# A change to a kernel

A Trainium2 kernel in Tile. Each change is traced through the code before it is run; then its result is given, and at the end why.

## The inputs

The reference program's inputs, by name, type and shape:

~~~text
x: float32 [1250, 1024]
src: int32 [40000]
dst: int32 [40000]
L0_gnn_W: float32 [1024, 1024]
L0_gnn_b: float32 [1024]
L0_ffn_Wq: float32 [16, 1024, 64]
L0_ffn_Wk: float32 [16, 1024, 64]
L0_ffn_Wv: float32 [16, 8, 1024, 64]
L0_ffn_Wo: float32 [16, 8, 64, 1024]
L0_ffn_Wsel_v: float32 [16, 8, 1024]
L0_ffn_Wsel_o: float32 [16, 8, 1024]
L0_ffn_ln1_g: float32 [1024]
L0_ffn_ln1_b: float32 [1024]
L0_ffn_ln2_g: float32 [1024]
L0_ffn_ln2_b: float32 [1024]
L0_ffn_W1: float32 [1024, 512]
L0_ffn_b1: float32 [512]
L0_ffn_W2: float32 [512, 1024]
L0_ffn_b2: float32 [1024]
~~~

## The kernel

This version passes the check below. Parts that the changes do not touch are left out, as marked.

~~~python
# ... lines 1 to 4 stand in the diff
from concourse import bass_isa, mybir
from concourse._compat import with_exitstack
from concourse.masks import make_identity
F32 = mybir.dt.float32
F32R = mybir.dt.float32r
F16 = mybir.dt.float16
BF16 = mybir.dt.bfloat16
I32 = mybir.dt.int32
AF = mybir.ActivationFunctionType
ALU = mybir.AluOpType
AX = mybir.AxisListType
PSUM = bass.MemoryType.PSUM
DRAM = bass.MemoryType.DRAM
N = 1250
E = 40000
D = 1024
H = 16
HD = 64
NX = 8
# ... lines 24 to 26 left out
P = 128
NT = 10
KT = 125
NZ = 4
CUT = NZ * KT
ND = D // P
# ... lines 33 to 48 stand in the diff
        lo, hi = (E * b / NT for b in (t, t + 1))
        more = [5.5 * (E * (b / NT) * (1 - b / NT)) ** 0.5 for b in (t, t + 1)]
        first = max(0, int((lo - more[0]) // P))
        last = min(NG - 1, int((hi + more[1]) // P))
        for g in range(first, last + 1):
            tiles[g].append(t)
    return tiles
@with_exitstack
def gnn_ffn_kernel(
# ... lines 58 to 75 left out
    b2: bass.AP,
    cos: bass.AP,
    sin: bass.AP,
    out: bass.AP,
):
    nc = tc.nc
    dram = ctx.enter_context(tc.tile_pool(name="dram", bufs=1, space=DRAM))
# ... lines 83 to 89 stand in the diff
    g_d = dram.tile([P, N], F32, name="g_d")
    big_d = [dram.tile([KT, N], F32, name=f"big_d{t}") for t in range(NT)]
    base = ctx.enter_context(tc.tile_pool(name="base", bufs=1))
    small = ctx.enter_context(tc.tile_pool(name="small", bufs=4))
    ident = base.tile([P, P], F32, name="ident")
    make_identity(nc, ident)
    eps = base.tile([P, 1], F32, name="eps")
    nc.vector.memset(eps, EPS)
    gate_v = base.tile([P, NT, P], F32, name="gate_v")
    raws = ctx.enter_context(tc.tile_pool(name="raws", bufs=2))
    ring = [(ctx.enter_context(tc.tile_pool(name="ring0", bufs=2)), 2)]
    turn = [0]
    def weights(block, lo_engine=None):
        k = turn[0]
        turn[0] = (k + 1) % sum(n for _, n in ring)
        for pool, n in ring:
            if k < n:
                break
            k -= n
        raw = raws.tile([P, D], F32, name="w_raw")
        nc.sync.dma_start(raw, block)
        hi = pool.tile([P, D], F32R, name="w_hi")
        nc.scalar.copy(hi, raw)
        lo = pool.tile([P, D], F32R, name="w_lo")
        (lo_engine or nc.gpsimd).tensor_tensor(lo, raw, hi.bitcast(F32), ALU.subtract)
        return hi, lo
    def grow(pool, n):
        ring.append((pool, n))
        turn[0] = 0
    def dot(p, lhs, rhs, start, stop):
# ... lines 120 to 136 stand in the diff
            for k in range(4):
                d0 = (4 * half + k) * P
                nc.tensor.transpose(p[:, k, :], y[:, d0 : d0 + P], ident[:KT, :KT])
            to = (slice(None), slice(4 * half, 4 * half + 4), slice(c0, c0 + KT))
            nc.scalar.copy(hi[to], p)
            nc.vector.tensor_tensor(lo[to], p, hi[to].bitcast(F32), ALU.subtract)
    def broadcast_row(pool, row, name):
        b = pool.tile([P, D], F32, name=name)
        nc.sync.dma_start(b, bass.AP(tensor=row.tensor, offset=row.offset, ap=[[0, P], [1, D]]))
        return b
    with ExitStack() as gctx:
        gpool = gctx.enter_context(tc.tile_pool(name="gpool", bufs=1))
        stream = gctx.enter_context(tc.tile_pool(name="stream", bufs=2))
# ... lines 150 to 175 stand in the diff
                        nc.sync.dma_start(ei[full : full + 1, :rest], node[full * ES :][None, :])
                    nc.sync.dma_start(ei[:full], node[: full * ES].rearrange("(s e) -> s e", e=ES))
                    nc.vector.tensor_copy(ef, ei)
# ... lines 179 to 190 stand in the diff
                    nc.vector.scalar_tensor_tensor(rcol, over, -float(FW), row if k == 1 else rcol,
# ... lines 192 to 203 stand in the diff
                b2r = bpool.tile([64, D], F32R, name="b2r")
                nc.scalar.copy(b2r, both)
                nc.vector.tensor_tensor(b2r[32:], both[32:], b2r[32:].bitcast(F32), ALU.subtract)
                ones2 = bpool.tile([64, P], F32, name="ones2")
# ... lines 208 to 237 stand in the diff
                    xt = xpool.tile([P, D], F32, name="xt")
# ... lines 239 to 278 stand in the diff
            for t in range(NT):
                for c in range(NT):
                    nc.tensor.matmul(pd[:, t : t + 1], lhsT=at16[:, c, KT * t : KT * (t + 1)], rhs=ones16[:KT],
                                     start=(c == 0), stop=(c == NT - 1))
            deg = bpool.tile([KT, NT], F32, name="deg")
            nc.vector.tensor_copy(deg, pd)
            nc.scalar.activation(ds[:KT], deg, AF.Sqrt)
# ... lines 286 to 294 left out
            nc.vector.tensor_scalar(bad, pt, float(E + N), None, op0=ALU.not_equal)
            nc.vector.tensor_copy(bad_i, bad)
        flag = nc.values_load(bad_i[0:1, 0:1], min_val=0, max_val=1)
        with tc.If(flag > 0):
            with tc.tile_pool(name="fpool", bufs=1) as fb, \
                    tc.tile_pool(name="fps", bufs=1, space=PSUM) as ps:
                ones_f = fb.tile([P, 1], F32, name="ones_f")
# ... lines 302 to 309 stand in the diff
                    nc.gpsimd.memset(cnt, 0.0)
                    nc.vector.tensor_copy(cnt[:, KT * t : KT * (t + 1)], ident[:KT, :KT])
                    with tc.For_i(0, SC) as s:
                        pa = ps.tile([KT, 3 * 512], F32, name="pa")
                        for g in range(G):
                            is_c = fb.tile([P, KT], F16, name="f_c", bufs=2)
                            nc.vector.tensor_scalar(is_c, iota[:, KT * t : KT * (t + 1)],
                                                    col3[:, bass.ds(s, 1), g], None, op0=ALU.is_equal)
                            is_r = fb.tile([P, N], F16, name="f_r", bufs=2)
# ... lines 319 to 337 left out
                nc.scalar.activation(ds[:KT], pd, AF.Sqrt)
                nc.vector.reciprocal(ds[:KT], ds[:KT])
                for t in range(NT):
                    p = ps.tile([KT, D], F32, name="fpx")
                    for c in range(NT):
# ... lines 343 to 350 stand in the diff
                                             start=(c == 0), stop=(c == NT - 1))
                    xt = fb.tile([KT, D], F32, name="fxt")
                    nc.sync.dma_start(xt, x[KT * t : KT * (t + 1), :])
                    nc.vector.scalar_tensor_tensor(xt, p, ds[:KT, t : t + 1], xt, op0=ALU.mult, op1=ALU.add)
# ... lines 355 to 439 stand in the diff
        nc.sync.dma_start(sin_s, sin)
        scale = tab.tile([P, 1], F32, name="scale")
        nc.vector.memset(scale[:HD], HD**-0.5)
# ... lines 443 to 471 stand in the diff
            nc.gpsimd.dma_start(kq, kq_d[h].bitcast(F32R))
            v2 = pool.tile([KT, NT, P], F32R, name="v2")
            nc.gpsimd.dma_start(v2, v_d[h].bitcast(F32R))
            for c in range(NQ):
                c0 = min(QB * c, N - QW)
                att = pool.tile([KT, NT, QW], F32, name="att", bufs=2)
# ... lines 478 to 485 left out
                part = pool.tile([KT, QW], F32, name="part")
# ... lines 487 to 491 left out
                hi = pool.tile([KT, NT, QW], F32R, name="att_hi")
                nc.scalar.copy(hi, att)
                part = pool.tile([KT, QW], F32, name="part")
# ... lines 495 to 497 left out
                lo = pool.tile([KT, NT, QW], F32R, name="att_lo")
# ... lines 499 to 501 left out
                p = psum.tile([P, QW], F32, name="po", bufs=1)
                for k in range(NT):
                    for part in (hi, lo):
                        nc.tensor.matmul(p, lhsT=v2[:, k, :], rhs=part[:, k, :],
                                         start=(k == 0 and part is hi), stop=(k == NT - 1 and part is lo))
                o = pool.tile([HD, QW], F32, name="o", bufs=2)
                nc.scalar.copy(o, p[HD:])
                nc.vector.tensor_tensor(o, p[:HD], o, ALU.add)
                nc.vector.reciprocal(total[:HD], total[:HD])
                nc.vector.tensor_tensor(o, o, total[:HD], ALU.mult)
                j, h2 = divmod(h, 2)
# ... lines 513 to 525 stand in the diff
            for t in range(NT):
                p = bank([KT, 512])
                for d in range(ND):
                    dot(p, z_of(t, d), [part[:, 512 * (d % 2) : 512 * (d % 2 + 1)] for part in w[d // 2]],
                        d == 0, d == ND - 1)
                gate = gate_v[:KT, t, NX * h : NX * (h + 1)]
                ve = pool.tile([KT, NX, HD], F32, name="ve")
                nc.vector.tensor_tensor(ve, p.rearrange("p (e k) -> p e k", e=NX),
                                        gate[:, :, None].to_broadcast([KT, NX, HD]), ALU.mult)
                v = pool.tile([KT, HD], F32, name="v")
                nc.vector.tensor_reduce(v, ve.rearrange("p e k -> p k e"), AX.X, ALU.add)
                v2 = pool.tile([KT, P], F32R, name="v2o")
                nc.scalar.copy(v2[:, :HD], v)
# ... lines 539 to 552 stand in the diff
                w = [weights(wo[j, 4 * half_e + i]) for i in range(4)]
                for c in range(NQ):
                    o = pool.tile([P, QB], F32, name="oc", bufs=2)
                    nc.sync.dma_start(o, o_d[j][:, QB * c : QB * (c + 1)])
                    gb = pool.tile([P, 4, QB], F32, name="gb", bufs=2)
                    for h2 in range(2):
                        r = NX * (2 * j + h2) + 4 * half_e
                        g = g_d[r : r + 4, QB * c : QB * (c + 1)]
                        nc.sync.dma_start(gb[HD * h2 : HD * (h2 + 1)],
                                          bass.AP(tensor=g.tensor, offset=g.offset, ap=[[0, HD], [N, 4], [1, QB]]))
                    for i in range(2):
                        mine = slice(KT * i, KT * (i + 1))
                        nc.vector.tensor_tensor(gb[:, :, mine], gb[:, :, mine],
                                                o[:, None, mine].to_broadcast([P, 4, KT]), ALU.mult)
                        hi = pool.tile([P, 4, KT], F32R, name="go_hi", bufs=2)
                        nc.scalar.copy(hi, gb[:, :, mine])
                        lo = pool.tile([P, 4, KT], F32R, name="go_lo", bufs=2)
                        nc.vector.tensor_tensor(lo, gb[:, :, mine], hi.bitcast(F32), ALU.subtract)
                        t = 2 * c + i
                        for half in range(2):
                            cols = slice(512 * half, 512 * half + 512)
                            p = bank([KT, 512])
                            for e in range(4):
                                dot(p, [part[:, e, :] for part in (hi, lo)], [part[:, cols] for part in w[e]],
# ... lines 577 to 640 stand in the diff
    ang = inv[:, None] * np.arange(N, dtype=np.float32)[None, :]
    cos = np.ones((2, HD, N), np.float32)
    sin = np.zeros((2, HD, N), np.float32)
    for a in range(2):
        cos[:, a * half : (a + 1) * half] = np.cos(ang)
        sin[:, a * half : (a + 1) * half] = np.sin(ang) * np.float32(2 * a - 1)
# ... lines 647 to 678 left out
def program(arrays):
    import concourse.bacc as bacc
    nc = bacc.Bacc("TRN2", target_bir_lowering=False, num_devices=1)
    args = [
        nc.dram_tensor(f"in_{name}", a.shape, mybir.dt.from_np(a.dtype), kind="ExternalInput").ap()
        for name, a in arrays.items()
    ]
    args.append(nc.dram_tensor("out_0", (N, D), F32, kind="ExternalOutput").ap())
# ... lines 687 to 694 left out
~~~

## The check

Each version is built for the chip and then run in the instruction-level simulator with its race detector on. The run must end, and the outputs must be finite and agree with the reference within bounds. A version can fail by a data race, a semaphore race, a deadlock, NaN or inf, wrong values, a read of memory that it has not written, or a refusal by the build. The simulator fills memory that was never written with NaN and refuses most reads of bytes that still belong to an earlier tile. Tile gives a tile its slot at its first write; tiles of one tag take their slots in the order in which the code first writes them, while other ready work may be reordered; a deadlock over slots is found when the kernel is built.

## Change 1, to the kernel above

~~~diff
--- before.py
+++ after.py
@@ -1,4 +1,5 @@
 from contextlib import ExitStack
+from itertools import chain
 import numpy as np
 import concourse.bass as bass
 import concourse.tile as tile
@@ -33,16 +34,16 @@
 NP = H // 2
 NF = F // P
 QW = 256
+IN_A = 45
 QB = 250
 NQ = N // QB
 ES = 1024
 SC = -(-E // ES)
 G = ES // P
 NG = -(-E // P)
-NFIELD = 5
-FW = N // NFIELD
-BITS = 5
-LIMIT = float(2 ** (24 - BITS * (NFIELD - 1)))
+NFIELD = 8
+FW = -(-N // NFIELD)
+BITS = 24 // NFIELD
 def cover():
     tiles = [[] for _ in range(NG)]
     for t in range(NT):
@@ -83,7 +84,6 @@
     xres_d = [dram.tile([KT, D], F32, name=f"xres_d{t}") for t in range(NT)]
     x1_d = [dram.tile([KT, D], F32, name=f"x1_d{t}") for t in range(NT)]
     z_d = [dram.tile([KT, D], F32, name=f"z_d{t}") for t in range(NT)]
-    h_d = [dram.tile([KT, D], F32, name=f"h_d{t}") for t in range(NT)]
     kq_d = [dram.tile([P, 3, N], F32, name=f"kq_d{h}") for h in range(H)]
     v_d = [dram.tile([KT, NT, P], F32, name=f"v_d{h}") for h in range(H)]
     o_d = [dram.tile([P, N], F32, name=f"o_d{j}") for j in range(NP)]
@@ -120,17 +120,24 @@
         nc.tensor.matmul(p, lhsT=lhs[0], rhs=rhs[0], start=start, stop=False)
         nc.tensor.matmul(p, lhsT=lhs[0], rhs=rhs[1], start=False, stop=False)
         nc.tensor.matmul(p, lhsT=lhs[1], rhs=rhs[0], start=False, stop=stop)
-    def normalize(out, x):
-        st = small.tile([P, 2, 6], F32, name="st")
+    def moments(x, tag):
+        st = small.tile([P, 2, 6], F32, name="st" + tag)
         for k in range(2):
             nc.vector.bn_stats(st[:KT, k, :], x[:, 512 * k : 512 * k + 512])
-        mv = small.tile([P, 2], F32, name="mv")
+        mv = small.tile([P, 2], F32, name="mv" + tag)
         nc.vector.bn_aggr(mv[:KT], st[:KT])
-        sd = small.tile([P, 1], F32, name="sd")
+        sd = small.tile([P, 1], F32, name="sd" + tag)
         nc.scalar.activation(sd[:KT], mv[:KT, 1:2], AF.Sqrt, bias=eps[:KT])
-        rs = small.tile([P, 1], F32, name="rs")
+        rs = small.tile([P, 1], F32, name="rs" + tag)
         nc.vector.reciprocal(rs[:KT], sd[:KT])
-        nc.vector.tensor_scalar(out, x, mv[:KT, 0:1], rs[:KT], op0=ALU.subtract, op1=ALU.mult)
+        return mv[:KT, 0:1], rs[:KT]
+    def normalize(out, x, tag):
+        mean, rs = moments(x, tag)
+        nc.vector.tensor_scalar(out, x, mean, rs, op0=ALU.subtract, op1=ALU.mult)
+    def affine(out, x, scale, shift, tag):
+        mean, rs = moments(x, tag)
+        nc.vector.scalar_tensor_tensor(out, x, mean, scale, op0=ALU.subtract, op1=ALU.mult)
+        nc.vector.scalar_tensor_tensor(out, out, rs, shift, op0=ALU.mult, op1=ALU.add)
     def transposed(hi, lo, c0, y, psum_tile):
         for half in range(2):
             p = psum_tile([P, 4, KT])
@@ -150,26 +157,27 @@
         at16 = gpool.tile([KT, NT, N], BF16, name="at16")
         ds = gpool.tile([P, NT], F32, name="ds")
         bad_i = gpool.tile([1, 1], I32, name="bad_i")
+        raw_ctx = gctx.enter_context(ExitStack())
+        rawp = raw_ctx.enter_context(tc.tile_pool(name="rawp", bufs=1, side="right"))
+        h_raw = [rawp.tile([KT, D], F32, name=f"h_raw{c}") for c in range(NT)]
         ends = {}
         e_ctx = gctx.enter_context(ExitStack())
         epool = e_ctx.enter_context(tc.tile_pool(name="epool", bufs=1))
         for name in ("c", "r"):
-            ends[name] = epool.tile([P, SC * G], F32, name="et" + name)
+            ends[name] = epool.tile([P, SC * G + NT], F32, name="et" + name)
         iota = epool.tile([P, N], F16, name="iota")
         nc.gpsimd.iota(iota, pattern=[[1, N]], base=0, channel_multiplier=0,
                        allow_small_or_imprecise_dtypes=True)
-        for t in range(NT):
-            nc.scalar.dma_start(xres_d[t], x[KT * t : KT * (t + 1), :])
         with ExitStack() as bctx:
             ps = bctx.enter_context(tc.tile_pool(name="bps", bufs=1, space=PSUM))
-            xpool = bctx.enter_context(tc.tile_pool(name="xpool", bufs=3))
+            xpool = bctx.enter_context(tc.tile_pool(name="xpool", bufs=2))
             bpool = bctx.enter_context(tc.tile_pool(name="bpool", bufs=1))
             with tc.tile_pool(name="ring1t", bufs=6) as r1:
                 grow(r1, 6)
                 full = E // ES
                 rest = E - full * ES
                 for name, node in (("c", dst), ("r", src)):
-                    ef = xpool.tile([P, ES], F32, name="xt")[:SC]
+                    ef = bpool.tile([P, ES], F32, name="ef")[:SC]
                     ei = ef.bitcast(I32)
                     if rest:
                         nc.gpsimd.memset(ei, -1)
@@ -179,12 +187,14 @@
                     p = ps.tile([P, G, SC], F32, name="pe", tag="tr", bufs=1)
                     for g in range(G):
                         nc.tensor.transpose(p[:, g, :], ef[:, g * P : (g + 1) * P], ident[:SC, :SC])
-                    nc.vector.tensor_copy(ends[name].rearrange("p (s g) -> p s g", g=G),
+                    nc.vector.tensor_copy(ends[name][:, : SC * G].rearrange("p (s g) -> p s g", g=G),
                                           p.rearrange("p g s -> p s g"))
+                    nc.gpsimd.iota(ends[name][:, SC * G :], pattern=[[KT, NT]], base=0, channel_multiplier=1,
+                                   allow_small_or_imprecise_dtypes=True)
                 col, row = ends["c"], ends["r"]
-                rcol = bpool.tile([P, SC * G], F32, name="rcol")
-                rval = bpool.tile([P, SC * G], F32, name="rval")
-                over = bpool.tile([P, SC * G], F32, name="over")
+                rcol = bpool.tile([P, SC * G + NT], F32, name="rcol")
+                rval = bpool.tile([P, SC * G + NT], F32, name="rval")
+                over = bpool.tile([P, SC * G + NT], F32, name="over")
                 nc.vector.memset(rval, 1.0)
                 for k in range(1, NFIELD):
                     nc.vector.tensor_scalar(over, row, float(FW * k), None, op0=ALU.is_ge)
@@ -192,12 +202,15 @@
                                                    op0=ALU.mult, op1=ALU.add)
                     step = float(2 ** (BITS * k) - 2 ** (BITS * (k - 1)))
                     nc.vector.scalar_tensor_tensor(rval, over, step, rval, op0=ALU.mult, op1=ALU.add)
-                own = bpool.tile([P, 2], F32, name="own")
-                nc.gpsimd.iota(own, pattern=[[KT, 2]], base=0, channel_multiplier=1,
-                               allow_small_or_imprecise_dtypes=True)
+                neg_rcol = over
+                nc.vector.tensor_scalar_mul(neg_rcol, rcol, -1.0)
+                neg_rval = bpool.tile([P, SC * G + NT], F32, name="neg_rval")
+                nc.vector.tensor_scalar_mul(neg_rval, rval, -1.0)
                 ident16 = bpool.tile([P, P], BF16, name="ident16")
                 nc.vector.tensor_copy(ident16, ident)
-                both = bpool.tile([64, D], F32, name="both")
+                ones16 = bpool.tile([P, 1], BF16, name="ones16")
+                nc.vector.memset(ones16, 1.0)
+                both = bpool.tile([P, ES], F32, name="both", tag="ef")[:64, :D]
                 nc.gpsimd.memset(both, 0.0)
                 for k in (0, 32):
                     nc.sync.dma_start(both[k : k + 1], gnn_b)
@@ -208,30 +221,46 @@
                 nc.vector.memset(ones2, 1.0)
                 ones2r = bpool.tile([64, P], F32R, name="ones2r")
                 nc.vector.tensor_copy(ones2r, ones2)
-                packed = bpool.tile([KT, NT, FW], F32, name="packed")
                 tiles = cover()
                 open_ = {}
+                peak = bpool.tile([KT, NT], F32, name="peak")
+                def one_hot(g, n, on_act):
+                    is_r = bpool.tile([P, FW], BF16, name="is_r", bufs=6)
+                    if on_act:
+                        away = bpool.tile([P, FW], F16, name="away", bufs=2)
+                        nc.scalar.activation(away[:n], iota[:n, :FW], AF.Abs, bias=neg_rcol[:n, g : g + 1])
+                        nc.scalar.activation(is_r[:n], away[:n], AF.Relu, bias=rval[:n, g : g + 1],
+                                             scale=neg_rval[:n, g : g + 1])
+                    else:
+                        nc.vector.tensor_scalar(is_r[:n], iota[:n, :FW], rcol[:n, g : g + 1], rval[:n, g : g + 1],
+                                                op0=ALU.is_equal, op1=ALU.mult)
+                    return is_r[:n]
                 def count(g):
                     into = tiles[g]
                     t0, n = into[0], len(into)
                     is_c = bpool.tile([P, 2 * KT], BF16, name="is_c", bufs=6)
                     nc.vector.tensor_scalar(is_c[:, : KT * n], iota[:, KT * t0 : KT * (t0 + n)],
                                             col[:, g : g + 1], None, op0=ALU.is_equal)
-                    is_r = bpool.tile([P, FW], BF16, name="is_r", bufs=6)
-                    nc.vector.tensor_scalar(is_r, iota[:, :FW], rcol[:, g : g + 1], rval[:, g : g + 1],
-                                            op0=ALU.is_equal, op1=ALU.mult)
+                    is_r = one_hot(g, P, g % 3 == 2)
                     for i, t in enumerate(into):
                         if t not in open_:
                             open_[t] = ps.tile([KT, FW], F32, name="pk", bufs=3)
                         nc.tensor.matmul(open_[t], lhsT=is_c[:, KT * i : KT * (i + 1)], rhs=is_r,
                                          start=(g == 0 or t not in tiles[g - 1]), stop=False)
                         if g == NG - 1 or t not in tiles[g + 1]:
-                            self_r = bpool.tile([P, FW], BF16, name="is_r", bufs=6)
-                            nc.vector.tensor_scalar(self_r[:KT], iota[:KT, :FW], own[:KT, t % 2 : t % 2 + 1],
-                                                    float(2 ** (BITS * (t // 2))), op0=ALU.is_equal, op1=ALU.mult)
-                            nc.tensor.matmul(open_[t], lhsT=ident16[:KT, :KT], rhs=self_r[:KT],
-                                             start=False, stop=True)
-                            nc.scalar.copy(packed[:, t, :], open_.pop(t))
+                            unpack(t)
+                def unpack(t):
+                    packed = open_.pop(t)
+                    nc.tensor.matmul(packed, lhsT=ident16[:KT, :KT], rhs=one_hot(SC * G + t, KT, False),
+                                     start=False, stop=True)
+                    packed_i = bpool.tile([KT, FW], I32, name="packed_i", bufs=2)
+                    nc.scalar.copy(packed_i, packed)
+                    nc.vector.tensor_reduce(peak[:, t : t + 1], packed_i, AX.X, ALU.max)
+                    fields = bpool.tile([KT, NFIELD, FW], I32, name="fields")
+                    for k in range(NFIELD):
+                        nc.vector.tensor_scalar(fields[:, k, :], packed_i, BITS * k, 2**BITS - 1,
+                                                op0=ALU.logical_shift_right, op1=ALU.bitwise_and)
+                    nc.scalar.copy(at16[:, t, :], fields.rearrange("p k c -> p (k c)")[:, :N])
                 ws = []
                 done = 0
                 for t in range(NT):
@@ -239,40 +268,30 @@
                     nc.sync.dma_start(xt[:KT], x[KT * t : KT * (t + 1), :])
                     if t == 0:
                         for d in range(ND):
-                            ws.append(weights(gnn_wt[d]))
+                            ws.append(weights(gnn_wt[d], nc.vector if d < 3 else nc.gpsimd))
                     y = stream.tile([P, D], F32, name="y")
-                    normalize(y[:KT], xt[:KT])
-                    yh = xpool.tile([P, ND, KT], F32R, name="yh", bufs=2)
-                    yl = xpool.tile([P, ND, KT], F32R, name="yl", bufs=2)
+                    normalize(y[:KT], xt[:KT], "l")
+                    yh = xpool.tile([P, ND, KT], F32R, name="yh")
+                    yl = xpool.tile([P, ND, KT], F32R, name="yl")
                     transposed(yh, yl, 0, y[:KT], lambda shape: ps.tile(shape, F32, name="tr2", bufs=2))
-                    hrow = stream.tile([KT, D], F32, name="hrow")
+                    pp = [ps.tile([KT, 512], F32, name="mm", bufs=2) for _ in range(2)]
                     for half in range(2):
-                        cols = slice(512 * half, 512 * half + 512)
-                        p = ps.tile([KT, 512], F32, name="mm", bufs=2)
-                        nc.tensor.matmul(p, lhsT=ones2r[:, :KT], rhs=b2r[:, cols], start=True, stop=False)
-                        for d in range(ND):
-                            dot(p, (yh[:, d, :], yl[:, d, :]), [w[:, cols] for w in ws[d]], False, d == ND - 1)
-                        nc.scalar.copy(hrow[:, cols], p)
-                    nc.sync.dma_start(h_d[t], hrow)
+                        nc.tensor.matmul(pp[half], lhsT=ones2r[:, :KT], rhs=b2r[:, 512 * half : 512 * half + 512],
+                                         start=True, stop=False)
+                    for d in range(ND):
+                        for half in range(2):
+                            dot(pp[half], (yh[:, d, :], yl[:, d, :]),
+                                [w[:, 512 * half : 512 * half + 512] for w in ws[d]], False, d == ND - 1)
+                    for half in range(2):
+                        nc.scalar.copy(h_raw[t][:, 512 * half : 512 * half + 512], pp[half])
                     upto = min(NG, -(-NG * (t + 1) // (NT - 1)))
                     for g in range(done, upto):
                         count(g)
                     done = upto
                 del ring[1:]
                 turn[0] = 0
-            packed_i = packed.bitcast(I32)
-            peak = bpool.tile([KT, 2], F32, name="peak")
-            for half in range(2):
-                some = slice(5 * half, 5 * half + 5)
-                nc.vector.tensor_reduce(peak[:, half : half + 1], packed[:, some, :], AX.XY, ALU.max)
-                nc.vector.tensor_copy(packed_i[:, some, :], packed[:, some, :])
-                for k in range(NFIELD):
-                    field = bpool.tile([KT, 5, FW], I32, name="field")
-                    nc.vector.tensor_scalar(field, packed_i[:, some, :], BITS * k, 2**BITS - 1,
-                                            op0=ALU.logical_shift_right, op1=ALU.bitwise_and)
-                    nc.scalar.copy(at16[:, some, FW * k : FW * (k + 1)], field)
-            ones16 = bpool.tile([P, 1], BF16, name="ones16")
-            nc.vector.memset(ones16, 1.0)
+            for t in range(NT):
+                nc.scalar.dma_start(xres_d[t], x[KT * t : KT * (t + 1), :])
             ones_c = bpool.tile([P, 1], F32, name="ones_c")
             nc.vector.memset(ones_c, 1.0)
             pd = ps.tile([KT, NT], F32, name="pd", tag="tr", bufs=1)
@@ -302,8 +321,8 @@
                 nc.vector.memset(ones_f, 1.0)
                 total = fb.tile([KT, N], F32, name="total")
                 nc.vector.memset(total, 0.0)
-                col3 = ends["c"].rearrange("p (s g) -> p s g", g=G)
-                row3 = ends["r"].rearrange("p (s g) -> p s g", g=G)
+                col3 = ends["c"][:, : SC * G].rearrange("p (s g) -> p s g", g=G)
+                row3 = ends["r"][:, : SC * G].rearrange("p (s g) -> p s g", g=G)
                 chunks = [(c, min(512, N - c)) for c in range(0, N, 512)]
                 for t in range(NT):
                     cnt = fb.tile([KT, N], F32, name="cnt")
@@ -343,8 +362,7 @@
                         bt = fb.tile([KT, KT], F32, name="bt", bufs=2)
                         nc.sync.dma_start(bt, big_d[c][:, KT * t : KT * (t + 1)])
                         hs = fb.tile([KT, D], F32, name="hs", bufs=2)
-                        nc.sync.dma_start(hs, h_d[c])
-                        nc.vector.tensor_scalar_mul(hs, hs, ds[:KT, c : c + 1])
+                        nc.vector.tensor_scalar_mul(hs, h_raw[c], ds[:KT, c : c + 1])
                         for half in range(2):
                             cols = slice(512 * half, 512 * half + 512)
                             nc.tensor.matmul(p[:, cols], lhsT=bt, rhs=hs[:, cols],
@@ -355,85 +373,102 @@
                     nc.sync.dma_start(xres_d[t], xt)
         e_ctx.close()
         psum = ctx.enter_context(tc.tile_pool(name="psum", bufs=1, space=PSUM))
-        def bank(shape, name="mm"):
-            return psum.tile(shape, F32, name=name, tag="mm", bufs=5)
+        def bank(shape):
+            return psum.tile(shape, F32, name="mm", tag="mm", bufs=5)
+        def side_bank(shape):
+            return psum.tile(shape, F32, name="s", tag="s", bufs=2)
         hpool = gctx.enter_context(tc.tile_pool(name="hpool", bufs=1))
         h_hi = [hpool.tile([KT, D], F32R, name=f"h_hi{c}") for c in range(NT)]
         h_lo = [hpool.tile([KT, D], F32R, name=f"h_lo{c}") for c in range(NT)]
-        for c in range(NT):
-            h = stream.tile([KT, D], F32, name="hrow")
-            nc.sync.dma_start(h, h_d[c])
-            nc.scalar.mul(h_hi[c], h, ds[:KT, c : c + 1])
-            nc.vector.scalar_tensor_tensor(h_lo[c], h, ds[:KT, c : c + 1], h_hi[c].bitcast(F32),
-                                           op0=ALU.mult, op1=ALU.subtract)
+        def sums(ts):
+            ats, pps = [], []
+            for t in ts:
+                at = hpool.tile([KT, NT, KT], F32R, name="at", bufs=2)
+                (nc.vector.tensor_copy if t == 0 else nc.scalar.copy)(at, at16[:, :, KT * t : KT * (t + 1)])
+                ats.append(at)
+                pps.append([bank([KT, 512]) for _ in range(2)])
+            for c in range(NT):
+                if ts[0] == 0:
+                    nc.scalar.mul(h_hi[c], h_raw[c], ds[:KT, c : c + 1])
+                    nc.vector.scalar_tensor_tensor(h_lo[c], h_raw[c], ds[:KT, c : c + 1], h_hi[c].bitcast(F32),
+                                                   op0=ALU.mult, op1=ALU.subtract)
+                for at, pp in zip(ats, pps):
+                    for part in (h_hi, h_lo):
+                        for half in range(2):
+                            nc.tensor.matmul(pp[half], lhsT=at[:, c, :],
+                                             rhs=part[c][:, 512 * half : 512 * half + 512],
+                                             start=(c == 0 and part is h_hi), stop=(c == NT - 1 and part is h_lo))
+            zs = []
+            for t, pp in zip(ts, pps):
+                x1 = stream.tile([P, D], F32, name="y")
+                nc.sync.dma_start(x1[:KT], xres_d[t])
+                for half in range(2):
+                    cols = slice(512 * half, 512 * half + 512)
+                    nc.vector.scalar_tensor_tensor(x1[:KT, cols], pp[half], ds[:KT, t : t + 1], x1[:KT, cols],
+                                                   op0=ALU.mult, op1=ALU.add)
+                z = hpool.tile([P, D], F32, name="z", bufs=2)
+                normalize(z[:KT], x1[:KT], "g")
+                nc.sync.dma_start(z_d[t], z[:KT])
+                nc.sync.dma_start(x1_d[t], x1[:KT])
+                zs.append(z)
+            return zs
+        zs = sums([0, 1])
+        raw_ctx.close()
         z_ctx = ctx.enter_context(ExitStack())
         zpool = z_ctx.enter_context(tc.tile_pool(name="zpool", bufs=1, side="right"))
         zT = [[zpool.tile([P, ND, CUT], F32R, name=f"zT0{k}") for k in range(2)]]
-        for t in range(NT):
-            at = hpool.tile([KT, NT, KT], F32R, name="at", bufs=2)
-            nc.scalar.copy(at, at16[:, :, KT * t : KT * (t + 1)])
-            x1 = stream.tile([P, D], F32, name="y")
-            nc.sync.dma_start(x1[:KT], xres_d[t])
-            pp = [bank([KT, 512]) for _ in range(2)]
-            for c in range(NT):
-                for part in (h_hi, h_lo):
-                    for half in range(2):
-                        nc.tensor.matmul(pp[half], lhsT=at[:, c, :], rhs=part[c][:, 512 * half : 512 * half + 512],
-                                         start=(c == 0 and part is h_hi), stop=(c == NT - 1 and part is h_lo))
-            for half in range(2):
-                cols = slice(512 * half, 512 * half + 512)
-                nc.vector.scalar_tensor_tensor(x1[:KT, cols], pp[half], ds[:KT, t : t + 1], x1[:KT, cols],
-                                               op0=ALU.mult, op1=ALU.add)
-            z = hpool.tile([P, D], F32, name="z", bufs=2)
-            normalize(z[:KT], x1[:KT])
-            nc.sync.dma_start(x1_d[t], x1[:KT])
-            nc.sync.dma_start(z_d[t], z[:KT])
-            if t < NZ:
-                transposed(zT[0][0], zT[0][1], KT * t, z[:KT], bank)
+        for t in range(2, NT):
+            new = sums([t])
+            if t - 2 < NZ:
+                transposed(zT[0][0], zT[0][1], KT * (t - 2), zs.pop(0)[:KT], side_bank)
+                zs += new
     grow(ctx.enter_context(tc.tile_pool(name="ring1", bufs=3)), 3)
     zpool2 = z_ctx.enter_context(tc.tile_pool(name="zpool2", bufs=1, side="right"))
     zT.append([zpool2.tile([P, ND, N - CUT], F32R, name=f"zT1{k}") for k in range(2)])
     def z_of(t, d):
         k = t if t < NZ else t - NZ
         return [part[:, d, KT * k : KT * (k + 1)] for part in zT[t >= NZ]]
-    with tc.tile_pool(name="gatep", bufs=1) as wpool, tc.tile_pool(name="gatet", bufs=2) as tmp:
+    def rest_of_z(pool):
+        for t in range(NZ, NT):
+            z = pool.tile([KT, D], F32, name="zb")
+            nc.sync.dma_start(z, z_d[t])
+            transposed(zT[1][0], zT[1][1], KT * (t - NZ), z, side_bank)
+            yield
+    def gates(wpool, tmp):
         first_wins = wpool.tile([P, NX], F32, name="first_wins")
         nc.gpsimd.iota(first_wins, pattern=[[-1, NX]], base=NX, channel_multiplier=0,
                        allow_small_or_imprecise_dtypes=True)
         gT = wpool.tile([P, N], F32, name="gT")
         sel = [weights(wsel[k]) for k in range(2)]
+        wide = [KT, 2 * H, NX]
+        order = first_wins[:KT, None, :].to_broadcast(wide)
+        def pick(chosen, v, m):
+            nc.vector.tensor_reduce(m, v, AX.X, ALU.max)
+            nc.vector.tensor_tensor(chosen, v, m[:, :, None].to_broadcast(wide), ALU.is_equal)
+            nc.vector.tensor_tensor(chosen, chosen, order, ALU.mult)
+            nc.vector.tensor_reduce(m, chosen, AX.X, ALU.max)
+            nc.vector.tensor_tensor(chosen, chosen, m[:, :, None].to_broadcast(wide), ALU.is_equal)
         for t in range(NT):
-            if t >= NZ:
-                z = tmp.tile([KT, D], F32, name="zb")
-                nc.sync.dma_start(z, z_d[t])
-                transposed(zT[1][0], zT[1][1], KT * (t - NZ), z, bank)
-            p = bank([KT, 2 * P])
+            p = side_bank([KT, 2 * P])
             for d in range(ND):
                 w = [part[:, 2 * P * (d % 4) : 2 * P * (d % 4 + 1)] for part in sel[d // 4]]
                 dot(p, z_of(t, d), w, d == 0, d == ND - 1)
             s, a, b, c = (tmp.tile([KT, 2 * H, NX], F32, name=k) for k in ("s", "a", "b", "chosen"))
             m = tmp.tile([KT, 2 * H], F32, name="m")
-            wide = [KT, 2 * H, NX]
-            order = first_wins[:KT, None, :].to_broadcast(wide)
             nc.scalar.activation(s.rearrange("p h e -> p (h e)"), p, AF.Sigmoid)
-            def pick(chosen, v):
-                nc.vector.tensor_reduce(m, v, AX.X, ALU.max)
-                nc.vector.tensor_tensor(chosen, v, m[:, :, None].to_broadcast(wide), ALU.is_equal)
-                nc.vector.tensor_tensor(chosen, chosen, order, ALU.mult)
-                nc.vector.tensor_reduce(m, chosen, AX.X, ALU.max)
-                nc.vector.tensor_tensor(chosen, chosen, m[:, :, None].to_broadcast(wide), ALU.is_equal)
-            pick(c, s)
+            pick(c, s, m)
             nc.vector.scalar_tensor_tensor(a, c, -2.0, s, op0=ALU.mult, op1=ALU.add)
-            pick(b, a)
+            pick(b, a, m)
             nc.vector.tensor_tensor(c, c, b, ALU.add)
             nc.vector.tensor_tensor(gate_v[:KT, t, :].rearrange("p (h e) -> p h e", h=H), s[:, :H, :], c[:, :H, :],
                                     ALU.mult)
             nc.vector.tensor_tensor(a[:, H:, :], s[:, H:, :], c[:, H:, :], ALU.mult)
-            pg = bank([P, KT])
+            pg = psum.tile([P, KT], F32, name="po", bufs=1)
             nc.tensor.transpose(pg, a[:, H:, :].rearrange("p h e -> p (h e)"), ident[:KT, :KT])
             nc.scalar.copy(gT[:, KT * t : KT * (t + 1)], pg)
+            yield
         nc.sync.dma_start(g_d, gT)
-    with tc.tile_pool(name="qktab", bufs=1) as tab, tc.tile_pool(name="qkwork", bufs=2) as work:
+    def queries_keys(tab, work):
         cos_s = tab.tile([P, N], F32, name="cos_s")
         nc.sync.dma_start(cos_s, cos)
         sin_s = tab.tile([P, N], F32, name="sin_s")
@@ -443,29 +478,45 @@
         nc.vector.memset(scale[HD:], 1.0)
         turn16 = [(i + NROT // 2) % NROT for i in range(NROT)]
         chunks = [(0, 0, CUT), (1, 0, 376), (1, 376, N - CUT - 376)]
-        for h in range(H):
-            w = weights(wqk[h])
-            hi = work.tile([P, N], F32R, name="qk_hi")
-            lo = work.tile([P, N], F32R, name="qk_lo")
-            for part2, c0, n in chunks:
-                p = bank([P, n])
-                for d in range(ND):
-                    dot(p, [part[:, P * d : P * (d + 1)] for part in w],
-                        [part[:, d, c0 : c0 + n] for part in zT[part2]], d == 0, d == ND - 1)
-                at_ = slice(CUT * part2 + c0, CUT * part2 + c0 + n)
-                raw = work.tile([P, CUT], F32, name="raw")[:, :n]
-                nc.scalar.mul(raw, p, scale)
-                turned = work.tile([P, CUT], F32, name="turned")[:, :n]
-                nc.vector.stream_shuffle(turned, raw, turn16)
-                nc.vector.tensor_tensor(turned, turned, sin_s[:, at_], ALU.mult)
-                nc.vector.tensor_tensor(raw, raw, cos_s[:, at_], ALU.mult)
-                nc.vector.tensor_tensor(raw, raw, turned, ALU.add)
-                nc.scalar.copy(hi[:, at_], raw)
-                nc.gpsimd.tensor_tensor(lo[:, at_], raw, hi[:, at_].bitcast(F32), ALU.subtract)
-            for k, part in enumerate((hi.bitcast(F32), lo.bitcast(F32))):
-                nc.sync.dma_start(kq_d[h][HD * k : HD * (k + 1), 0, :], part[HD:])
-                for half in range(2):
-                    nc.sync.dma_start(kq_d[h][HD * half : HD * (half + 1), 1 + k, :], part[:HD])
+        pieces = [(h, k) for h in range(H) for k in range(3)]
+        pieces[:6] = [(0, 0), (1, 0), (0, 1), (0, 2), (1, 1), (1, 2)]
+        heads = {}
+        for h, k in pieces:
+            if h not in heads:
+                heads[h] = (weights(wqk[h]), work.tile([P, N], F32R, name="qk_hi"),
+                            work.tile([P, N], F32R, name="qk_lo"))
+            w, hi, lo = heads[h]
+            part2, c0, n = chunks[k]
+            p = bank([P, n])
+            for d in range(ND):
+                dot(p, [part[:, P * d : P * (d + 1)] for part in w],
+                    [part[:, d, c0 : c0 + n] for part in zT[part2]], d == 0, d == ND - 1)
+            at_ = slice(CUT * part2 + c0, CUT * part2 + c0 + n)
+            raw = work.tile([P, CUT], F32, name="raw")[:, :n]
+            nc.scalar.mul(raw, p, scale)
+            turned = work.tile([P, CUT], F32, name="turned")[:, :n]
+            nc.vector.stream_shuffle(turned, raw, turn16)
+            nc.vector.tensor_tensor(turned, turned, sin_s[:, at_], ALU.mult)
+            nc.vector.tensor_tensor(raw, raw, cos_s[:, at_], ALU.mult)
+            nc.vector.tensor_tensor(raw, raw, turned, ALU.add)
+            nc.scalar.copy(hi[:, at_], raw)
+            nc.gpsimd.tensor_tensor(lo[:, at_], raw, hi[:, at_].bitcast(F32), ALU.subtract)
+            if k == 2:
+                for j, part in enumerate((hi.bitcast(F32), lo.bitcast(F32))):
+                    nc.sync.dma_start(kq_d[h][HD * j : HD * (j + 1), 0, :], part[HD:])
+                    for half in range(2):
+                        nc.sync.dma_start(kq_d[h][HD * half : HD * (half + 1), 1 + j, :], part[:HD])
+            yield
+    def interleave(main, side, first, every):
+        due = float(first)
+        for k, _ in enumerate(main):
+            while k + 1 >= due:
+                due = due + every if next(side, "end") != "end" else float("inf")
+        for _ in side:
+            pass
+    with tc.tile_pool(name="qktab", bufs=1) as tab, tc.tile_pool(name="qkwork", bufs=2) as work, \
+            tc.tile_pool(name="gatet", bufs=2) as tmp:
+        interleave(queries_keys(tab, work), chain(rest_of_z(work), gates(tab, tmp)), 1, 1)
     def attention(heads, pool):
         for h in heads:
             kq = pool.tile([P, 3, N], F32R, name="kq")
@@ -513,13 +564,6 @@
                 nc.sync.dma_start(o_d[j][HD * h2 : HD * (h2 + 1), QB * c : QB * (c + 1)],
                                   o[:, QB * c - c0 : QB * (c + 1) - c0])
                 yield
-    def interleave(main, side, first, every):
-        due = float(first)
-        for k, _ in enumerate(main):
-            while k + 1 >= due:
-                due = due + every if next(side, "end") != "end" else float("inf")
-        for _ in side:
-            pass
     def values(pool):
         for h in range(H):
             w = [weights(wv[h, k]) for k in range(4)]
@@ -539,14 +583,10 @@
                 nc.gpsimd.tensor_tensor(v2[:, HD:], v, v2[:, :HD].bitcast(F32), ALU.subtract)
                 nc.sync.dma_start(v_d[h][:, t, :], v2.bitcast(F32))
                 yield
-    with tc.tile_pool(name="vpool", bufs=2) as vpool, tc.tile_pool(name="attp", bufs=1) as apool:
-        interleave(values(vpool), attention(range(H // 2), apool), 21, 3.45)
-    z_ctx.close()
-    grow(ctx.enter_context(tc.tile_pool(name="ring2", bufs=2)), 2)
-    acc_pool = ctx.enter_context(tc.tile_pool(name="acc_pool", bufs=1))
-    acc = [acc_pool.tile([KT, D], F32, name=f"acc{t}") for t in range(NT)]
-    def outputs(pool):
+    acc = []
+    def outputs(acc_pool, pool):
         for t in range(NT):
+            acc.append(acc_pool.tile([KT, D], F32, name=f"acc{t}"))
             nc.sync.dma_start(acc[t], z_d[t])
         for j in range(NP):
             for half_e in range(2):
@@ -577,64 +617,75 @@
                                     e == 0, e == 3)
                             nc.vector.tensor_tensor(acc[t][:, cols], acc[t][:, cols], p, ALU.add)
                         yield
-    with tc.tile_pool(name="gop", bufs=1) as gop:
-        with tc.tile_pool(name="attp2", bufs=1) as apool:
-            main = outputs(gop)
-            few = (next(main) for _ in range(140))
-            interleave(few, attention(range(H // 2, H), apool), 1, 3.4)
-        ftab_ring = ctx.enter_context(tc.tile_pool(name="ring3", bufs=1, side="right"))
-        ftab = ctx.enter_context(tc.tile_pool(name="ftab", bufs=1, side="right"))
-        work = ctx.enter_context(tc.tile_pool(name="fwork", bufs=2, side="right"))
-        grow(ftab_ring, 1)
-        for _ in main:
-            pass
-    b1_s = ftab.tile([P, NF], F32, name="b1_s")
-    nc.sync.dma_start(b1_s, b1)
-    g1, c1 = broadcast_row(ftab, ln1_g, "g1"), broadcast_row(ftab, ln1_b, "c1")
-    b2_s = broadcast_row(ftab, b2, "b2_s")
-    g2, c2 = broadcast_row(ftab, ln2_g, "g2"), broadcast_row(ftab, ln2_b, "c2")
-    w1s = [weights(w1[k]) for k in range(4)]
-    w2s = [weights(w2[k]) for k in range(4)]
-    for c in range(NQ):
-        sT = [work.tile([P, ND, QW], F32R, name=f"sT{k}") for k in range(2)]
-        x1s = []
-        for i in range(2):
-            s = acc[2 * c + i]
-            normalize(s, s)
-            nc.vector.tensor_tensor(s, s, g1[:KT], ALU.mult)
-            nc.vector.tensor_tensor(s, s, c1[:KT], ALU.add)
-            transposed(sT[0], sT[1], KT * i, s, bank)
-            nc.gpsimd.tensor_tensor(s, s, b2_s[:KT], ALU.add)
+    def feed_forward(ftab, work):
+        b1_s = ftab.tile([P, NF], F32, name="b1_s")
+        nc.sync.dma_start(b1_s, b1)
+        g1, c1 = broadcast_row(ftab, ln1_g, "g1"), broadcast_row(ftab, ln1_b, "c1")
+        b2_s = broadcast_row(ftab, b2, "b2_s")
+        g2, c2 = broadcast_row(ftab, ln2_g, "g2"), broadcast_row(ftab, ln2_b, "c2")
+        def first_norm(c):
+            sT = [work.tile([P, ND, QW], F32R, name=f"sT{k}") for k in range(2)]
+            for i in range(2):
+                s = acc[2 * c + i]
+                affine(s, s, g1[:KT], c1[:KT], "a")
+                transposed(sT[0], sT[1], KT * i, s, side_bank)
+                nc.gpsimd.tensor_tensor(s, s, b2_s[:KT], ALU.add)
+            for part in sT:
+                nc.scalar.copy(part[:, :, 2 * KT :], part[:, :, : QW - 2 * KT].bitcast(F32))
+            return sT
+        def last_norm(t):
+            s = acc[t]
             x1 = work.tile([KT, D], F32, name="x1")
-            nc.sync.dma_start(x1, x1_d[2 * c + i])
+            nc.sync.dma_start(x1, x1_d[t])
             nc.gpsimd.tensor_tensor(x1, x1, c2[:KT], ALU.add)
-            x1s.append(x1)
-        for part in sT:
-            nc.scalar.copy(part[:, :, 2 * KT :], part[:, :, : QW - 2 * KT].bitcast(F32))
-        hT = [work.tile([P, NF, QW], F32R, name=f"hT{k}", bufs=1) for k in range(2)]
-        for f in range(NF):
-            p = bank([P, QW])
-            for d in range(ND):
-                w = [part[:, 512 * (d % 2) + P * f : 512 * (d % 2) + P * (f + 1)] for part in w1s[d // 2]]
-                dot(p, w, [part[:, d, :] for part in sT], d == 0, d == ND - 1)
-            r = work.tile([P, QW], F32, name="relu")
-            nc.scalar.activation(r, p, AF.Relu, bias=b1_s[:, f : f + 1])
-            nc.scalar.copy(hT[0][:, f, :], r)
-            nc.vector.tensor_tensor(hT[1][:, f, :], r, hT[0][:, f, :].bitcast(F32), ALU.subtract)
-        for i in range(2):
-            s = acc[2 * c + i]
-            for half in range(2):
-                cols = slice(512 * half, 512 * half + 512)
-                p = bank([KT, 512])
-                for f in range(NF):
-                    dot(p, [part[:, f, KT * i : KT * (i + 1)] for part in hT], [part[:, cols] for part in w2s[f]],
-                        f == 0, f == NF - 1)
-                nc.vector.tensor_tensor(s[:, cols], s[:, cols], p, ALU.add)
-            normalize(s, s)
-            nc.vector.tensor_tensor(s, s, g2[:KT], ALU.mult)
-            nc.vector.tensor_tensor(s, s, x1s[i], ALU.add)
-            t = 2 * c + i
+            affine(s, s, g2[:KT], x1, "b")
             nc.sync.dma_start(out[KT * t : KT * (t + 1), :], s)
+        sT = first_norm(0)
+        yield
+        w1s = [weights(w1[k]) for k in range(4)]
+        w2s = [weights(w2[k], nc.vector if k % 2 else nc.gpsimd) for k in range(4)]
+        for c in range(NQ):
+            hT = [work.tile([P, NF, QW], F32R, name=f"hT{k}", bufs=1) for k in range(2)]
+            for f in range(NF):
+                p = bank([P, QW])
+                for d in range(ND):
+                    w = [part[:, 512 * (d % 2) + P * f : 512 * (d % 2) + P * (f + 1)] for part in w1s[d // 2]]
+                    dot(p, w, [part[:, d, :] for part in sT], d == 0, d == ND - 1)
+                r = work.tile([P, QW], F32, name="relu")
+                nc.scalar.activation(r, p, AF.Relu, bias=b1_s[:, f : f + 1])
+                nc.scalar.copy(hT[0][:, f, :], r)
+                nc.vector.tensor_tensor(hT[1][:, f, :], r, hT[0][:, f, :].bitcast(F32), ALU.subtract)
+            if c + 1 < NQ:
+                sT = first_norm(c + 1)
+            for i in range(2):
+                s = acc[2 * c + i]
+                for half in range(2):
+                    cols = slice(512 * half, 512 * half + 512)
+                    p = bank([KT, 512])
+                    for f in range(NF):
+                        dot(p, [part[:, f, KT * i : KT * (i + 1)] for part in hT],
+                            [part[:, cols] for part in w2s[f]], f == 0, f == NF - 1)
+                    nc.vector.tensor_tensor(s[:, cols], s[:, cols], p, ALU.add)
+                last_norm(2 * c + i)
+    f_ctx = ctx.enter_context(ExitStack())
+    with tc.tile_pool(name="attp", bufs=1) as apool:
+        heads = attention(range(H), apool)
+        with tc.tile_pool(name="vpool", bufs=2) as vpool:
+            interleave(values(vpool), (next(heads) for _ in range(IN_A)), 12, 148 / IN_A)
+        z_ctx.close()
+        grow(ctx.enter_context(tc.tile_pool(name="ring2", bufs=3, side="right")), 3)
+        acc_pool = ctx.enter_context(tc.tile_pool(name="acc_pool", bufs=1, side="right"))
+        gop = ctx.enter_context(tc.tile_pool(name="gop", bufs=1, side="right"))
+        main = outputs(acc_pool, gop)
+        interleave((next(main) for _ in range(140)), heads, 1, 139 / (H * NQ - IN_A))
+    ftab = f_ctx.enter_context(tc.tile_pool(name="ftab", bufs=1))
+    work = f_ctx.enter_context(tc.tile_pool(name="fwork", bufs=2))
+    tail = feed_forward(ftab, work)
+    for t, _ in enumerate(main):
+        if t == 4:
+            next(tail)
+    for _ in tail:
+        pass
 def rotation():
     half = NROT // 2
     inv = np.float32(10000.0) ** (-np.arange(half, dtype=np.float32) / np.float32(half))
~~~

### Trace

1. Inventory, in diff order.
   - Imports and constants: `NFIELD` 5→8, `FW` 250→157, `BITS` 5→3, `IN_A` added, `LIMIT` and `h_d` removed.
   - `moments`/`normalize`/`affine`: `small` tags get suffixes l, g, a, b.
   - Build phase: `h_raw` in `rawp` (right side), ten self-loop columns in `ends`, `both` on tag `ef`, `one_hot` partly on ScalarE, `unpack` per tile, `pp` pair on tag `mm`.
   - `xres_d` copies move later; the fallback reads `h_raw`.
   - `bank` and `side_bank` (tag `s`, 2 bufs); `sums`, with zT[0] filled two tiles late.
   - `rest_of_z`, `gates` and `queries_keys` become generators run by `interleave(..., 1, 1)`.
   - Values and attention share one pool; `outputs`, `feed_forward` and right-side pools are rearranged.

2. Packed counts. 8·157 = 1256 ≥ 1250 and 8·3 = 24 bits. The largest field weight is 2^21, a power of two and exact in BF16; sums stay below 2^24, exact in fp32, while each field holds at most 7. On the ScalarE path, `away` is |iota − rcol|, at most a few hundred and exact in F16. Then Relu(rval − rval·away) gives rval at equality and 0 elsewhere. A padded row has rcol = −1, away ≥ 1, result 0. The self column SC·G + t = 320 + t holds 125t + p, written by the `iota` into `ends[name][:, SC * G :]` before `rcol` is formed. `fields` flattened and cut at `:N` maps column 157k + c correctly. How `peak` is consumed, and whether `LIMIT` is still named, lies in omitted lines 286 to 294; nothing is concluded from them.

3. Does `neg_rcol = over` clobber a live value? The last read of `over` is the final `rval` update; the negation follows on the same tile and Tile tracks it. Tag `ef` carries ef, ef, `both` in one slot. The transposes that read the second ef precede `both`'s memset, so the slot frees. Build PSUM: tr 1 + tr2 2 + mm 2 + pk 3 = 8 banks.

4. Build-phase space, in bytes per partition, padded to 32: base 5664, small 2560, raws 8192, ring0 16384, gpool 25120, stream 8192, rawp 40960, epool 5216, xpool 24192, ring1t 49152. That is 185632. bpool's printed tiles are ef 4096, four columns 5376, ident16 256, ones16 32, b2r 4096, ones2 pair 1024, peak 64, is_c 3072, is_r 1920, away 640, packed_i 1280, fields 5024, ones_c 32, deg 64 = 26976. Total 212608, against about 212,800. That leaves about 200 bytes for the small omitted tiles, so it is tight but no overflow is shown.

5. Tail space: ctx pools 57376 (base, small, raws, ring0, ring1 24576), ring2 24576, acc 40960, gop 18112, ftab 20512, fwork 51200 (taking F = 512 from four `w2` blocks) = 212736, again under about 212,800.

6. `sums` and tag `z`, 2 bufs. z0 and z1 come from `sums([0, 1])`. At t = 2 the third z is normalized in code before `transposed(..., zs.pop(0)...)` reads z0. Does this lock? The third z's first write waits for z0's release, and that needs z0's transposes. Those need only z0, tag `s` and zT[0], and none depends on the third z. Ready work may be reordered, so they run and z0 frees. At t = 6 no popped reader remains and only DMAs hold the old tile. No cycle appears. zpool's space was `rawp`'s; its readers in the `ts[0] == 0` pass finish without needing zT.

7. PSUM afterwards: mm 5, s 2, po 1 = 8. `p = side_bank([KT, 2 * P])` is 1 KiB, one bank. `pg` on tag `po` is [P, KT], 500 bytes, within one bank.

8. Who fills zT[1] before `queries_keys` reads it? The removed gates loop ran `if t >= NZ: ... transposed(zT[1]...)` for every t in a pool block before the query block began, so all 750 columns stood written. Now the only writer is `rest_of_z`, one tile of 125 columns per `next`, t = 4 to 9.

9. Run `interleave(main, side, 1, 1)` by hand, due = 1.0.
   - k = 0: main runs piece (0,0), chunk (0,0,500), zT[0] only, all written. `k + 1 >= due` is 1 ≥ 1, so one `next(side)`: t = 4 writes zT[1] columns 0:125. due = 2; the while ends.
   - k = 1: main runs piece (1,0), zT[0] again. One `next(side)`: t = 5 writes columns 125:250. due = 3.
   - k = 2: main runs piece (0,1), chunk (1, 0, 376). Its matmuls read `part[:, d, c0 : c0 + n]` = columns 0:376 of both zT[1] parts, before the generator yields.
   Columns 250:375 belong to t = 6 and 375 to t = 7. Neither transpose has been issued.

10. Could something else close this? The piece order puts two zT[0] pieces first, but they buy only two side steps; covering 376 columns takes four and all 750 take six. Could Tile's reordering put t = 6 earlier? Dependencies follow code order: a later write to bytes an earlier instruction reads must follow that read. So the scheduler holds t = 6's writes behind these matmuls. Did a previous owner write them under this name? zT[1] is newly allocated in `zpool2`, after `gctx` closes, and no memset touches it. The bytes are either fresh or left from earlier tiles.

11. Continuation: k = 3, piece (0,2), reads columns 376:750 with only 375 written, so it misses all of its input. Pieces (1,1) and (1,2) follow; (1,1) at k = 4 has 500 columns and is covered, while (1,2) at k = 5 has 625 of 750. The gates start only after six side steps, so their own reads of zT[1] are covered.

12. Remaining places. `qk_hi`/`qk_lo` have two bufs for the two heads open at once. `acc[t]` is appended and loaded from `z_d` before use. In the tail, `next(tail)` at t == 4 asks for `first_norm(0)`, which uses acc[0] and acc[1]. With 140 of 160 output steps taken, 20 remain: four column pairs of two tiles per step for the last four half-blocks. Step 140 opens the last of them only at remaining index 15, so acc[0] gets a later add in code after `first_norm(0)` if indices run c = 0..4 per half-block. The loop body over `range(2)` for i yields where printed indentation places it, after both i or each; with 8·2·5 = 80 steps per c or 160 per tile, the last half-block begins at index 10 of 20 in the second reading, and 140 of 160 fits that one. The `yield` sits at the i level, so this is 160.

13. Correction to step 12: with a yield per i, each half-block has 10 steps; 20 remain, and the last half-block starts at remaining index 10. Index 4 would precede the final adds to acc[0] if `half_e` is outside c, as printed. `w = [weights(...)]` under `half_e` supports that, but the exact loop lines between 539 and 552 are not fully printed, so this stays a secondary concern.

14. Weighing. The read in step 9 occurs on every schedule, early in the query phase, before the tail of step 13. Space is tight but adds up. The forecast is a read of zT[1] columns never written, refused or NaN at the first (0,1) matmuls.

Verdict before the run: it reads memory that it has not written, or goes out of bounds (chance of passing: 4 in 100).

### Result

The version read memory that it had not written, or went out of bounds.

~~~text
RuntimeError: Attempt to read data for sbuf tensor zT10_5539 (id: 1400) accessed memory that's potentially conflicting with
  - w_hi_315 (line 111, id: 58)
  - h_lo6_4834 (line 382, id: 1324)
~~~

## Trying a fix

Steps 9 to 11 found it: `zT10_5539` is zT[1]'s first part, read at column 250 and beyond before t = 6; `w_hi_315` (line 111) and `h_lo6_4834` (line 382) are former owners. Four tiles must precede piece (0,1), six (0,2). Step 13's early norm needs acc[0] and acc[1] finished.

~~~diff
--- before.py
+++ after.py
@@ -434,5 +434,6 @@
             nc.sync.dma_start(z, z_d[t])
             transposed(zT[1][0], zT[1][1], KT * (t - NZ), z, side_bank)
-            yield
+            if (t - NZ) % 2:
+                yield
     def gates(wpool, tmp):
         first_wins = wpool.tile([P, NX], F32, name="first_wins")
@@ -683,5 +684,5 @@
     tail = feed_forward(ftab, work)
     for t, _ in enumerate(main):
-        if t == 4:
+        if t == 14:
             next(tail)
     for _ in tail:
~~~

Two side steps now write 500 columns before (0,1) reads 376, and the third completes 750 before (0,2). The gates start at k = 3 and last read `sel` at k = 12, before head 5 takes a `ring1` slot at k = 15. No tile grows. The last adds to acc[0] and acc[1] come at remaining indices 10 and 11, so index 14 is safe. Left-out lines and tight space remain the risk. Chance of passing: 82 in 100.

The patched version passed the check.

The run confirms that zT[1] is written ahead of every read, and the patch cures the fault. The interleaving stays: only the z steps are paired, so the gates start three turns earlier. The move to `t == 14` delays the first norm past the last adds to `acc[0]` and `acc[1]`; index 11 would already do. No run tested that hunk alone, and the patched version was not run on a chip.

## Why change 1 failed

The check's rule decides: most reads of bytes that still belong to an earlier tile are refused, and this one was. Before the change, the whole `if t >= NZ:` loop stood in a block ahead of the queries.

By the code, code order also decides the second place: a norm issued before the last adds normalizes an incomplete sum. No run showed this.

By the code a chip would be harmed (not run): matmuls would take other tiles' bytes into queries and keys.

The trace in hindsight. Step 9 decided it, and the message's `zT10` bears it out. Step 12 is false at "the last four half-blocks": 20 remaining steps are two half-blocks of ten, one tile a step. Its "only at remaining index 15" is also false: the last half-block opens at index 10, as step 13 says. Step 13's "not fully printed" is false: `for half_e in range(2):` ends one hunk, and `w = [weights(wo[j, 4 * half_e + i])` comes next.

The doubt there was therefore a second fault by the code, not run alone: `if t == 4:` normalizes `acc[0]` and `acc[1]` before their last adds at indices 10 and 11. The patched version has `if t == 14:` and lacks it. Step 1 is false at "Values and attention share one pool": values keep `vpool`, and it is the two halves of attention that now share `attp`. Step 2 left `peak` and `LIMIT` to omitted lines. The space sums recount correctly.

To carry over. When a loop that filled a tile becomes a generator interleaved with its reader, count the columns written before each reader step against the columns that step reads, starting with the first step that touches the tile.
